# A change to a kernel

A Trainium2 kernel in raw Bass. Each change is traced through the code before it is run; then its result is given, and at the end why.

## The inputs

From the reference program:

~~~python
kernel_name = 'mk_hybrid_d2_jaxref_r8_3f3c28'
~~~

The reference program's inputs, by name, type and shape:

~~~text
L0_attn_a_x: float32 [4, 1024, 128]
L0_attn_a_W_in: float32 [128, 128]
L0_attn_a_b_in: float32 [128]
L0_attn_a_log_A: float32 [16, 8]
L0_attn_a_B_p: float32 [16, 8]
L0_attn_a_C_p: float32 [16, 8]
L0_attn_a_W_out: float32 [128, 128]
L0_attn_a_b_out: float32 [128]
L0_attn_a_gamma: float32 [128]
L0_attn_a_beta: float32 [128]
L0_attn_b_Wq: float32 [128, 128]
L0_attn_b_bq: float32 [128]
L0_attn_b_Wk: float32 [128, 128]
L0_attn_b_bk: float32 [128]
L0_attn_b_Wv: float32 [128, 128]
L0_attn_b_bv: float32 [128]
L0_ffn_gate: float32 [128, 8]
L0_ffn_experts_w1: float32 [8, 128, 512]
L0_ffn_experts_w2: float32 [8, 512, 128]
L0_ffn_experts_w3: float32 [8, 128, 512]
L1_attn_a_Wq: float32 [128, 128]
L1_attn_a_bq: float32 [128]
L1_attn_a_Wk: float32 [128, 128]
L1_attn_a_bk: float32 [128]
L1_attn_a_Wv: float32 [128, 128]
L1_attn_a_bv: float32 [128]
L1_attn_a_Wp: float32 [128, 128]
L1_attn_a_bp: float32 [128]
L1_attn_a_rel_bias_table: float32 [32, 16]
L1_attn_b_w_qkv: float32 [128, 3072]
L1_attn_b_w_out: float32 [1024, 128]
L1_attn_b_ln_g: float32 [128]
L1_attn_b_ln_b: float32 [128]
L1_attn_b_mem_beta: float32 [1, 16, 1, 1]
L1_ffn_w_router: float32 [128, 4]
L1_ffn_w_v: float32 [4, 128, 1024]
L1_ffn_w_proj: float32 [4, 512, 128]
~~~

## The kernel

This version passes the check below. Parts that the changes do not touch are left out, as marked.

~~~python
from contextlib import ExitStack
import concourse.bass as bass
from concourse import mybir
F32 = mybir.dt.float32
U32 = mybir.dt.uint32
I32 = mybir.dt.int32
ALU = mybir.AluOpType
ACT = mybir.ActivationFunctionType
AX_X = mybir.AxisListType.X
P = 128
BATCH, SEQ = 4, 1024
NT = BATCH * SEQ // P
CT = 4
CHUNK = CT * P
NC_ = NT // CT
EPS = 1e-5
class Scope:
    def __init__(self, nc, ctx, prefix):
        self.nc, self.ctx, self.prefix, self.sems = nc, ctx, prefix, []
    def sb(self, name, shape, dt=F32):
        return self.ctx.enter_context(self.nc.sbuf_tensor(f"{self.prefix}_{name}", shape, dt))
    def ps(self, name, shape, dt=F32):
        return self.ctx.enter_context(self.nc.psum_tensor(f"{self.prefix}_{name}", shape, dt))
    def sem(self, name):
        self.sems.append(self.nc.alloc_semaphore(f"{self.prefix}_{name}"))
        return self.sems[-1]
    def clear(self):
        self.nc.clear_and_free_semaphores(self.sems)
        self.nc.all_engine_barrier()
class Chain:
    def __init__(self, eng, sem, base=0):
        self.eng, self.sem, self.base, self.n = eng, sem, base, 0
# ... lines 33 to 47 left out
def tile_of(t, n):
    return t[:, bass.ds(n, 1), :].rearrange("p a d -> p (a d)")
def some(k):
    return not isinstance(k, int) or k > 0
def load_and_constants(nc, g, x):
# ... lines 53 to 64 stand in the diff
            @block.gpsimd
            def _(pool):
                nc.gpsimd.memset(g.ident[:], 0.0).then_inc(zeroed, 1)
                nc.gpsimd.memset(g.eps[:], EPS)
                nc.gpsimd.memset(g.ones[:], 1.0)
                nc.gpsimd.iota(g.iota8[:], pattern=[[1, 8]], base=0, channel_multiplier=0,
                               allow_small_or_imprecise_dtypes=True)
# ... lines 72 to 79 stand in the diff
                last.then_inc(stats_done, 1)
                dve.wait_ge(stats_done, 1)
                for n in range(NT):
                    nc.vector.bn_aggr(g.MV[:, n, :], raw[:, n, :])
        s.clear()
class Norm:
    def __init__(self, nc, g, s, bufs=1):
        self.nc, self.g = nc, g
        self.std = s.sb("std", [P, NT])
        self.RS = s.sb("rstd", [P, NT])
        self.xn = s.sb("xn", [P, CT, P])
        self.std_ready, self.rs_ready = s.sem("std_ready"), s.sem("rs_ready")
    def act_std(self, act):
        self.nc.scalar.activation(self.std[:], self.g.MV[:, :, 1], ACT.Sqrt, bias=self.g.eps[:, 0:1]).then_inc(self.std_ready, 1)
# ... lines 94 to 106 left out
        last = nc.vector.bn_stats(raw[:, k, :], tile_of(g.X, c * CT + k))
    ch.link(last)
    for k in range(CT):
        last = nc.vector.bn_aggr(g.mv4[:, k, :], raw[:, k, :])
    ch.link(last)
    return nc.vector.tensor_copy(g.MV[:, bass.ds(c * CT, CT), :], g.mv4[:])
def ssm_layer(nc, g, w_in_t, b_in, log_a, b_p, c_p, w_out_t, b_out, gamma, beta):
    with ExitStack() as ctx:
# ... lines 115 to 128 left out
        loaded = s.sem("loaded")
# ... lines 130 to 135 left out
        with nc.Block() as block:
            @block.sync
            def _(sp):
                for dst, src in ((win[:], w_in_t), (wout[:], w_out_t),
                                 (cols[:, 0:1], b_in.rearrange("(p a) -> p a", a=1)),
                                 (cols[:, 1:2], log_a.rearrange("h (d a) -> (h d) a", a=1)),
                                 (cols[:, 2:3], b_p.rearrange("h (d a) -> (h d) a", a=1)),
                                 (cols[:, 3:4], c_p.rearrange("h (d a) -> (h d) a", a=1)),
                                 (rows[:, 0, :], gamma.partition_broadcast(P)),
                                 (rows[:, 1, :], beta.partition_broadcast(P))):
                    sp.dma_start(dst, src).then_inc(loaded, 16)
                for k in range(CT):
                    sp.dma_start(bo4[:, k, :], b_out.rearrange("(a n) -> a n", a=1)).then_inc(loaded, 16)
            @block.scalar
            def _(act):
                norm.act_std(act)
                act.wait_ge(loaded, 16 * 12)
                nc.scalar.activation(cols[:, 6:7], cols[:, 1:2], ACT.Exp).then_inc(e_ready, 1)
                act.wait_ge(consts_ready, 1)
                def incoming(c):
                    act.wait_ge(xn_turned, c + 1)
                    nc.scalar.activation(xt[:], ps_t[:], ACT.Copy).then_inc(xt_ready, 1)
                    act.wait_ge(h_ready, c + 1)
                    act.wait_ge(y_ready, c + 1)
                    nc.scalar.activation(bh[:], ps_h[:], ACT.Identity, bias=cols[:, 5:6], scale=cols[:, 2:3]).then_inc(bh_ready, 1)
                def outgoing(c):
                    act.wait_ge(mv_ready, c + 1)
                    nc.scalar.activation(so[:], mv[:, :, 1], ACT.Sqrt, bias=g.eps[:, 0:1]).then_inc(so_ready, 1)
                incoming(0)
                with act.Fori(1, NC_) as c:
                    incoming(c)
                    outgoing(c - 1)
                outgoing(NC_ - 1)
            @block.tensor
            def _(pe):
                pe.wait_ge(consts_ready, 1)
                with pe.Fori(0, NC_ // 2) as i:
                    for u in range(2):
                        c = i * 2 + u
                        pe.wait_ge(xn_ready, c + 1)
                        for k in range(CT):
                            last = nc.tensor.transpose(ps_t[:, k * P:k * P + P], norm.xn[:, k, :], g.ident[:])
                        last.then_inc(xn_turned, 1)
                        pe.wait_ge(xt_ready, c + 1)
                        pe.wait_ge(y_ready, c + 1)
                        nc.tensor.matmul(ps_h[:], win[:], xt[:], start=True, stop=True).then_inc(h_ready, 1)
                        pe.wait_ge(y_ready, c + 2)
                        pe.wait_ge(o_used, c + 1)
                        nc.tensor.matmul(ps_o[:].rearrange("p a b -> p (a b)"), g.ones[0:1, :], bo4[:].rearrange("p a b -> p (a b)"), start=True, stop=False, skip_group_check=True)
                        for k in range(CT):
                            last = nc.tensor.matmul(ps_o[:, k, :], y[:, u, k * P:k * P + P], woc[:], start=False, stop=True, skip_group_check=True)
                        last.then_inc(o_ready, 1)
            @block.vector
            def _(dve):
# ... lines 190 to 233 left out
                norm.dve_rows(NC_ - 1).then_inc(xn_ready, 1)
                outgoing(NC_ - 2)
# ... lines 236 to 242 stand in the diff
    TOKENS = NT * P
    HALF = 12582912.0
    with ExitStack() as ctx:
        s = Scope(nc, ctx, name)
# ... lines 247 to 256 left out
        earlier = s.sb("earlier", [P, P])
# ... lines 258 to 273 left out
        now, then = s.sb("now", [P, 2, 1], U32), s.sb("then", [P, 2, 1], U32)
# ... lines 275 to 283 left out
        ps = s.ps("ps", [P, 8, 512])
        ps_l = ps[:, 6, 0:NT * E].rearrange("p (t e) -> p t e", e=E)
        ps_rank, ps_count = (ps[:, i, 0:NT * E].rearrange("p (t e) -> p t e", e=E) for i in (0, 1))
        names = ("std_ready", "ready", "made", "xn_ready", "xn_stored0", "xn_stored1", "xn_turned", "xt_ready", "lg_ready",
                 "gap_ready", "ex_ready", "hots_ready", "ranks_ready", "oh_ready", "ohs_ready", "values_ready", "oh_used", "table_ready", "chain", "combine_chain",
                 "picked", "xs_loaded0", "xs_loaded1", "x_turned", "xst_ready", "gu_ready", "silu_ready", "hid_ready", "h_turned", "ht_ready",
                 "y_ready", "y_copied", "y_stored0", "y_stored1", "y_loaded0", "y_loaded1", "y_loaded2", "y_loaded3", "weighted", "combined")
        S = {n: s.sem(n) for n in names}
# ... lines 292 to 301 stand in the diff
                    for r in range(top):
                        sp.dma_start(got[:, buf, r], y_rows[bass.ds(c * CHUNK + r * TOKENS, CHUNK), :].rearrange("(k p) d -> p k d", p=P)).then_inc(S[f"y_loaded{buf}"], 16)
                for buf in range(4):
                    load(buf, buf)
                for buf in range(4):
                    sp.wait_ge(S["combined"], buf + 1)
                    load(4 + buf, buf)
            @block.gpsimd
            def _(pool):
                approx = dict(allow_small_or_imprecise_dtypes=True)
                nc.gpsimd.memset(earlier[:], 1.0).then_inc(S["made"], 1)
                pool.wait_ge(S["made"], 1)
# ... lines 314 to 350 left out
            def _(act):
# ... lines 352 to 390 left out
            def _(pe):
# ... lines 392 to 485 left out
            def _(dve):
# ... lines 487 to 572 left out
                def pick(n, par):
# ... lines 574 to 637 left out
def landmark_layer(nc, g, wq, bq, wk, bk, wv, bv):
    TB = SEQ // P
# ... lines 640 to 643 left out
    with ExitStack() as ctx:
# ... lines 645 to 647 left out
        brow = s.sb("brow", [1, 3, P])
# ... lines 649 to 653 left out
        bias = s.sb("bias", [P, 3 * P])
# ... lines 655 to 659 left out
        loaded, made, chain, spread = (s.sem(n) for n in ("loaded", "made", "chain", "spread"))
# ... lines 661 to 668 left out
        with nc.Block() as block:
            @block.sync
            def _(sp):
                for i, (m, b) in enumerate(((wq, bq), (wk, bk), (wv, bv))):
                    sp.dma_start(w[:, i, :], m).then_inc(loaded, 16)
                    sp.dma_start(brow[:, i, :], b.rearrange("(a n) -> a n", a=1)).then_inc(loaded, 16)
            @block.gpsimd
            def _(pool):
                nc.gpsimd.memset(avg[:], 1.0 / RUN).then_inc(made, 1)
                pool.wait_ge(made, 1)
                nc.gpsimd.affine_select(out=avg[:], in_=avg[:], compare_op=ALU.is_ge, fill=0.0, base=RUN * WIN,
                                        pattern=[[-RUN, WIN + LM]], channel_multiplier=1).then_inc(made, 1)
# ... lines 681 to 686 stand in the diff
                def copy_xt(b, h):
                    act.wait_ge(turned, b * 2 + h + 1)
                    nc.scalar.activation(xt[:, h, :], ps_t[:].rearrange("p a b -> p (a b)"), ACT.Copy).then_inc(copied, 1)
                def sequence(b, last):
                    for t in range(TB + 2):
                        n = b * TB + t
                        if t < TB:
# ... lines 694 to 697 left out
                            nc.scalar.activation(eq[:, t % 4, :], ps_qkv[:, t % 4, 0:P], ACT.Exp, bias=nmx[:, t, 0:1], accum_out=sums[:, t, 0:1]).then_inc(exp_ready, 1)
# ... lines 699 to 710 left out
            def _(pe):
# ... lines 712 to 764 left out
            def _(dve):
# ... lines 766 to 817 left out
                with dve.Fori(0, BATCH - 1) as b:
# ... lines 819 to 825 stand in the diff
    KD = NP * NP * D
    KM = KD + NP
    G4 = 4
    NG = H // G4
    U = BATCH * NG
    SCALE = 1.0 / D ** 0.5
    NEG = -1.0e30
    W2 = 2 * P
    BF = mybir.dt.bfloat16
# ... lines 835 to 842 left out
    def span(q4, kt):
        lo, hi = max(kt * P, q4 * CHUNK), q4 * CHUNK + CHUNK
        return lo, min(max(kt * P + W2, lo), hi), hi
    def idle(*_):
# ... lines 847 to 853 stand in the diff
            for h in range(2):
                project(0, side, h, n)
                n += 1
            for part in range(4):
                split(0, side, part)
# ... lines 859 to 922 left out
        gather_y(U - 1, n)
        turn_y(BATCH - 1, n + 1)
        out(BATCH - 1, n + 2)
# ... lines 926 to 937 stand in the diff
        rot = s.sb("rot", [P, 2, CHUNK])
        full = s.sb("full", [P, SEQ])
        piece = s.sb("piece", [P, NP, SEQ], BF)
        stacks = s.sb("stacks", [KM, 3, 2, G4, SEQ], BF)
        vp = s.sb("vp", [P, 2, TB, H, D + 1])
# ... lines 943 to 965 stand in the diff
        rot_ready, full_ready = s.sem("rot_ready"), s.sem("full_ready")
# ... lines 967 to 970 left out
        slot_filled, slot_free = s.sem("slot_filled"), [s.sem("slot_free0"), s.sem("slot_free1")]
# ... lines 972 to 974 left out
        def slot(n):
            return ps[:, 2 * (n % 2):2 * (n % 2) + 2, :]
# ... lines 977 to 979 left out
            return S0 + i % NSB
# ... lines 981 to 995 stand in the diff
                        k, ready = made[part]
                        sp.wait_ge(ready, b * 2 + side + 1)
                        sp.dma_start(dram_piece[b % 2, side, k].rearrange("d h t -> h d t"), piece[:, k, :]).then_inc(pieces_stored[side], 16)
                def stack(u):
                    b, gr = u // NG, u % NG
                    for side in range(2):
                        sp.wait_ge(pieces_stored[side], (b + 1) * NP * 16)
                    if u >= 3:
                        sp.wait_ge(st_ready, (u - 2) * NS)
                    for side in range(2):
                        for a in range(NP):
                            rows = stacks[a * NP * D:(a + 1) * NP * D, u % 3, side]
                            if side == 0:
                                src = dram_piece[b % 2, 0, a, :, gr * G4:gr * G4 + G4, :].unsqueeze(0).to_broadcast([NP, D, G4, SEQ])
                                sp.dma_start(rows, src).then_inc(stacks_loaded[u % 3], 16)
                            else:
                                src = dram_piece[b % 2, 1, :, :, gr * G4:gr * G4 + G4, :]
                                sp.dma_start(rows, src).then_inc(stacks_loaded[u % 3], 16)
                def lower(u, n):
# ... lines 1015 to 1051 stand in the diff
                    act.wait_ge(xt_ready, b + 1)
                    act.sem_inc(slot_free[n % 2], 1)
                def split(b, side, part):
                    k = b * 2 + side
                    if part == 0:
                        act.wait_ge(full_ready, k * 2 + 2)
                        if k:
                            act.wait_ge(pieces_stored[1 - side], (k + 1) // 2 * NP * 16)
                        nc.scalar.activation(piece[:, 0, :], full[:], ACT.Copy).then_inc(piece1, 1)
                    if part == 2:
                        act.wait_ge(rest1, k + 1)
                        nc.scalar.activation(piece[:, 1, :], full[:], ACT.Copy).then_inc(piece2, 1)
                def values(b, n):
                    act.wait_ge(slot_filled, n + 1)
# ... lines 1066 to 1073 stand in the diff
                    for j in range(j0, j0 + 2):
                        i = u * NS + bi * G4 + j
# ... lines 1076 to 1083 stand in the diff
                    k = 2 * u + (bi > 1) - 1
# ... lines 1085 to 1087 left out
                    nc.scalar.activation(ysb[:, k % 2, :], ps[:, 7, :], ACT.Copy).then_inc(y_copied, 1)
                def turn_y(b, n):
                    act.wait_ge(slot_filled, n + 1)
                    nc.scalar.activation(oT, slot_row(n), ACT.Copy).then_inc(oT_ready, 1)
                    act.wait_ge(oT_ready, b + 1)
                    act.sem_inc(slot_free[n % 2], 1)
                walk(turn_x=turn_x, split=split, values=values, scores=scores, copy_y=copy_y, turn_y=turn_y)
            @block.tensor
            def _(pe):
# ... lines 1097 to 1109 stand in the diff
                    for k in range(TB):
                        last = nc.tensor.transpose(slot_row(n)[:, k * P:k * P + P], xn[:, k, :], g.ident[:])
                    last.then_inc(slot_filled, 1)
                def project(b, side, h, n):
# ... lines 1114 to 1117 left out
                    last.then_inc(slot_filled, 1)
                def values(b, n):
                    claim(n)
                    for h in range(2):
                        nc.tensor.matmul(slot(n)[:, h, :], g.ones[0:1, :], bc(brow[:, 0, :], CT), start=True, stop=False, skip_group_check=True)
                        for k in range(CT):
                            last = nc.tensor.matmul(slot(n)[:, h, k * P:k * P + P], xt[:, h * CHUNK + k * P:h * CHUNK + k * P + P], w[:, 4, :],
                                                    start=False, stop=True, skip_group_check=True)
                    last.then_inc(slot_filled, 1)
                def top(u, t, n):
# ... lines 1128 to 1135 left out
                    last.then_inc(slot_filled, 1)
                def lower(u, n):
                    pe.wait_ge(m_ready, u + 1)
                    claim(n)
                    nc.tensor.transpose(slot_row(n)[0:ROWS, 0:P], m_all[:], g.ident[:]).then_inc(slot_filled, 1)
                def scores(u, bi, j0):
                    q4, kt = blocks[bi]
                    lo, mid, hi = span(q4, kt)
# ... lines 1144 to 1150 stand in the diff
                        if i >= NSB:
                            pe.wait_ge(p_ready, i - NSB + 1)
                        last = nc.tensor.matmul(ps[:, tile_bank(i), lo - c0:hi - c0], stacks[:, u % 3, 1, j, kt * P:kt * P + P], stacks[:, u % 3, 0, j, lo:hi],
                                                start=True, stop=(lo == mid), skip_group_check=True)
                        if lo < mid:
                            for k in range(NP):
# ... lines 1157 to 1159 left out
                def products(u, bi):
                    u, bi = (u, bi - 1) if bi else (u - 1, NB - 1)
                    q4, kt = blocks[bi]
                    lo, _, hi = span(q4, kt)
# ... lines 1164 to 1174 left out
                def gather_y(u, n):
# ... lines 1176 to 1180 left out
                def turn_y(b, n):
# ... lines 1182 to 1185 left out
                    last.then_inc(slot_filled, 1)
                def out(b, n):
                    pe.wait_ge(oT_ready, b + 1)
                    claim(n)
                    for h in range(2):
                        nc.tensor.matmul(slot(n)[:, h, :], g.ones[0:1, :], bc(brow[:, 1, :], CT), start=True, stop=False, skip_group_check=True)
                        for k in range(CT):
                            last = nc.tensor.matmul(slot(n)[:, h, k * P:k * P + P], oT[:, h * CHUNK + k * P:h * CHUNK + k * P + P], w[:, 5, :],
                                                    start=False, stop=True, skip_group_check=True)
                    last.then_inc(slot_filled, 1)
                walk(turn_x=turn_x, project=project, values=values, top=top, lower=lower, scores=scores, products=products,
                     gather_y=gather_y, turn_y=turn_y, out=out)
            @block.vector
# ... lines 1199 to 1209 stand in the diff
                def turn_x(b, n):
                    if b:
                        dve.wait_ge(xt_ready, b)
                    for k in range(TB):
                        t = b * TB + k
                        last = nc.vector.tensor_scalar(xn[:, k, :], g.X[:, t, :], g.MV[:, t, 0:1], norm_rs[:, t:t + 1], ALU.subtract, ALU.mult)
                    last.then_inc(xn_ready, 1)
                def project(b, side, h, n):
                    k = b * 4 + side * 2 + h
                    tt = slice(h * CHUNK, h * CHUNK + CHUNK)
                    dve.wait_ge(slot_filled, n + 1)
                    for i in range(2):
                        last = nc.vector.scalar_tensor_tensor(rot[:, i], slot(n)[:, i, :], bcol[:, 2 * side + i:2 * side + i + 1], cs[:, i, tt], ALU.add, ALU.mult)
                    last.then_inc(slot_free[n % 2], 1)
                    dve.wait_ge(slot_free[n % 2], n // 2 + 1)
# ... lines 1225 to 1228 left out
                def split(b, side, part):
                    k = b * 2 + side
                    if part == 1:
                        dve.wait_ge(piece1, k + 1)
                        nc.vector.tensor_tensor(full[:], full[:], piece[:, 0, :], ALU.subtract).then_inc(rest1, 1)
                    if part == 3:
# ... lines 1235 to 1253 stand in the diff
                    lo = max(qt - 1, 0) * P
                    hi = qt * P + P
                    if lo:
                        nc.vector.tensor_reduce(m_far[:, u % 2, t:t + 1], slot_row(n)[:, 0:lo], AX_X, ALU.max)
                    nc.vector.tensor_tensor_reduce(spill[:, n % 2, 0:hi - lo], slot_row(n)[:, lo:hi], bias_q[:, h, W2 - (hi - lo):W2], 1.0, NEG,
                                                   ALU.add, ALU.max, m_near[:, u % 2, t:t + 1]).then_inc(slot_free[n % 2], 1)
                    if t >= ROWS - 2:
                        dve.wait_ge(slot_free[n % 2], n // 2 + 1)
                def join(u):
# ... lines 1263 to 1265 left out
                def lower(u, n):
# ... lines 1267 to 1276 left out
                def gather_y(u, n):
# ... lines 1278 to 1283 left out
                    nc.vector.tensor_tensor(yy[:, :, gr * G4 * D:gr * G4 * D + G4 * D].rearrange("p t (j d) -> p t j d", d=D),
                                            turned[:, :, :, 0:D], yrs[:].unsqueeze(3).to_broadcast([P, TB, G4, D]), ALU.mult).then_inc(yy_ready, 1)
                    dve.wait_ge(yy_ready, u + 1)
                    dve.sem_inc(slot_free[n % 2], 1)
                def out(b, n):
                    dve.wait_ge(slot_filled, n + 1)
# ... lines 1290 to 1292 left out
                    dve.sem_inc(slot_free[n % 2], 1)
                    for k in range(TB):
                        last = nc.vector.bn_stats(raw[:, k, :], g.X[:, b * TB + k, :])
                    ch.link(last)
                    for k in range(TB):
# ... lines 1298 to 1304 stand in the diff
    W = SEQ // SEG
    QH = 4
    NQ = H // QH
    PB = QH // 2
    SCALE = D ** -0.5
    E1 = D + 1
    STEPS = NQ * 8
    with ExitStack() as ctx:
# ... lines 1313 to 1315 left out
        wv_s = s.sb("wv", [P, H * D])
        wo = s.sb("wo", [P, H // 2, P])
        lncol = s.sb("lncol", [P, 2])
        cs = s.sb("cs", [P, 2, SEG])
        mask = s.sb("mask", [P, SEG])
        gate = s.sb("gate", [P, 3, H])
# ... lines 1322 to 1333 left out
        s1, s2 = s.sb("s1", [P, QH, SEG]), s.sb("s2", [P, QH, SEG])
        pe_, pt = s.sb("pe_", [P, QH, SEG]), s.sb("pt", [P, 2, QH, SEG])
# ... lines 1336 to 1348 left out
        S = {n: s.sem(n) for n in names}
# ... lines 1350 to 1353 left out
        def segment(w, project, recall, update, turn, add, first=False, last=False):
# ... lines 1355 to 1370 left out
        with nc.Block() as block:
            @block.sync
            def _(sp):
                for i, m in enumerate((wq, wq_sw, wk, wk_sw)):
                    sp.dma_start(w4[:, i], m.rearrange("d (n f) -> d n f", f=P)).then_inc(S["loaded"], 16)
                sp.dma_start(wv_s[:], wv).then_inc(S["loaded"], 16)
                sp.dma_start(wo[:], w_out.rearrange("(n f) d -> f n d", f=P)).then_inc(S["loaded"], 16)
                sp.dma_start(lncol[:, 0:1], ln_g.rearrange("(p a) -> p a", a=1)).then_inc(S["loaded"], 16)
                sp.dma_start(lncol[:, 1:2], ln_b.rearrange("(p a) -> p a", a=1)).then_inc(S["loaded"], 16)
                sp.dma_start(cs[:], rope).then_inc(S["loaded"], 16)
                sp.dma_start(gate[:, 0, :], mem_beta.rearrange("a h b c -> (a h b c)").partition_broadcast(P)).then_inc(S["loaded"], 16)
            @block.gpsimd
            def _(pool):
# ... lines 1384 to 1398 left out
                def project(w, q, k):
# ... lines 1400 to 1410 left out
                def update(w, q, k):
                    if q == 0 and some(w):
                        pool.wait_ge(S["ot_ready"], w)
                    pool.wait_ge(S["m2_ready"], k + 1)
                    nc.gpsimd.tensor_tensor(oo[:, q * QH * D:(q + 1) * QH * D].rearrange("p (h d) -> p h d", h=QH), m1[:, q % 2], m2[:], ALU.add).then_inc(S["o_ready"], 1)
# ... lines 1416 to 1421 left out
            def _(act):
# ... lines 1423 to 1432 left out
                def project(w, q, k):
# ... lines 1434 to 1463 left out
            def _(pe):
                def project(w, q, k):
# ... lines 1466 to 1513 left out
                def update(w, q, k):
                    r = q % 2
                    if isinstance(k, int) and k == W * NQ - 1:
                        pe.wait_ge(S["mem_ready"], k)
                    else:
                        pe.wait_ge(S["sk_copied"], k + 2)
                    pe.wait_ge(S["ue_ready"], k + 1)
                    for h in range(QH):
                        half, c = slice(D * (h % 2), D * (h % 2) + D), h // 2 * BATCH * D
                        last = nc.tensor.matmul(b_up[half, c:c + BATCH * D], skt[:, q, h // 2, half], uu_e[:, r, h].rearrange("p b d -> p (b d)"), start=True, stop=True, skip_group_check=True)
                    last.then_inc(S["upd_ready"], 1)
                    pe.wait_ge(S["pte_ready"], k + 1)
                    if some(k):
                        pe.wait_ge(S["m2_ready"], k)
                    for h in range(QH):
                        last = nc.tensor.matmul(b_pv[:, h * D:h * D + D], pt_e[:, r, h].rearrange("p b t -> p (b t)"), vt[:, q, h, :], start=True, stop=True)
                    last.then_inc(S["pv_ready"], 1)
# ... lines 1531 to 1556 left out
            def _(dve):
# ... lines 1558 to 1567 left out
                def project(w, q, k, ch):
# ... lines 1569 to 1673 left out
                    ch.link(dve_new_stats(nc, dve, g, raw, c, ch))
# ... lines 1675 to 1680 stand in the diff
        g = Globals()
        g.X = s.sb("x", [P, NT, P])
        g.MV, g.mv4 = s.sb("mv", [P, NT, 2]), s.sb("mv4", [P, CT, 2])
        g.ident, g.ones = s.sb("ident", [P, P]), s.sb("ones", [P, P])
# ... lines 1685 to 1691 stand in the diff
        g.weights_loaded = s.sem("weights_loaded")
        def load_weights(sp):
            for dst, src in ((gate[:], a["L0_ffn_gate"]), (w1[:], a["L0_ffn_experts_w1"].rearrange("e h i -> h e i")),
                             (w3[:], a["L0_ffn_experts_w3"].rearrange("e h i -> h e i")),
                             (w2[:], a["L0_ffn_experts_w2"].rearrange("e (b i) h -> i e b h", i=P))):
# ... lines 1697 to 1732 stand in the diff
            @block.sync
            def _(sp):
                sp.dma_start(out.rearrange("b (n p) d -> p (b n) d", p=P), g.X[:]).then_inc(g.stored, 16)
                sp.wait_ge(g.stored, 16)
def shape_constants():
    import math
    import numpy as np
    T, D = 1024, 8
# ... lines 1741 to 1743 left out
    rope = np.stack([np.tile(np.concatenate([cos, cos]), (16, 1)), np.tile(np.concatenate([-sin, sin]), (16, 1))], 1)
# ... lines 1745 to 1749 left out
    pick = np.zeros((33, 2, 384), np.float32)
    for u in range(384):
        for side, n in ((0, u - 128), (1, 255 - u)):
# ... lines 1753 to 1775 left out
    for i, side in enumerate("qk"):
# ... lines 1777 to 1792 left out
~~~

## The check

Each version is built for the chip and then run in the instruction-level simulator with its race detector on. The run must end, and the outputs must be finite and agree with the reference within bounds. A version can fail by a data race, a semaphore race, a deadlock, NaN or inf, wrong values, a read of memory that it has not written, or a refusal by the build. The simulator fills memory that was never written with NaN and refuses most reads of bytes that still belong to an earlier tile.

## Change 1, to the kernel above

~~~diff
--- before.py
+++ after.py
@@ -53,12 +53,16 @@
     with ExitStack() as ctx:
         s = Scope(nc, ctx, "init")
         raw = s.sb("raw", [P, NT, 6])
+        ps = s.ps("ps", [16, 2, 512])
         x_loaded, zeroed = s.sem("x_loaded"), s.sem("zeroed")
+        table_loaded, table_ended, buckets_ready = s.sem("table_loaded"), s.sem("table_ended"), s.sem("buckets_ready")
         stats_done = s.sem("stats_done")
         with nc.Block() as block:
             @block.sync
             def _(sp):
                 xs = x.rearrange("b (n p) d -> p (b n) d", p=P)
+                sp.dma_start(g.ca.table[0:32, :], g.ca.table_in).then_inc(table_loaded, 16)
+                sp.dma_start(g.ca.pick, g.ca.pick_in).then_inc(table_loaded, 16)
                 for c in range(NC_):
                     sp.dma_start(g.X[:, CT * c:CT * c + CT, :], xs[:, CT * c:CT * c + CT, :]).then_inc(x_loaded, 16)
                 g.load_weights(sp)
@@ -72,8 +76,18 @@
                 pool.wait_ge(zeroed, 1)
                 nc.gpsimd.affine_select(out=g.ident[:], in_=g.ident[:], compare_op=ALU.not_equal, fill=1.0,
                                         base=0, pattern=[[-1, P]], channel_multiplier=1)
+            @block.tensor
+            def _(pe):
+                pe.wait_ge(table_loaded, 32)
+                pe.wait_ge(table_ended, 1)
+                for a in range(2):
+                    last = nc.tensor.matmul(ps[:, a, 0:384], g.ca.table[:], g.ca.pick[:, a * 384:a * 384 + 384], start=True, stop=True)
+                last.then_inc(buckets_ready, 1)
             @block.vector
             def _(dve):
+                nc.vector.memset(g.ca.table[32:33, :], 1.0).then_inc(table_ended, 1)
+                dve.wait_ge(buckets_ready, 1)
+                nc.vector.tensor_copy(g.ca.bias_rows, ps[:, :, 0:384])
                 dve.wait_ge(x_loaded, 16 * NC_)
                 for n in range(NT):
                     last = nc.vector.bn_stats(raw[:, n, :], g.X[:, n, :])
@@ -236,7 +250,7 @@
                 scan(NC_ - 1, 1)
                 outgoing(NC_ - 1)
         s.clear()
-def expert_layer(nc, g, name, experts, top, weights, gate_w, up_g, up_u, down):
+def expert_layer(nc, g, name, experts, top, weights, gate_w, up_g, up_u, down, early=lambda sp: None, late=lambda sp: None):
     IB = 4
     E = experts
     SLOTS = top * NT + E
@@ -292,10 +306,12 @@
         with nc.Block() as block:
             @block.sync
             def _(sp):
+                early(sp)
                 with sp.Fori(0, NC_ // 2) as i:
                     for par in range(2):
                         hold(sp, S["xn_ready"], i * 2 + (par + 1))
                         sp.dma_start(xn_rows[bass.ds((i * 2 + par) * CHUNK, CHUNK), :].rearrange("(k p) d -> p k d", p=P), xn[:, par]).then_inc(S[f"xn_stored{par}"], 16)
+                late(sp)
                 for par in range(2):
                     sp.wait_ge(S[f"y_stored{par}"], SLOTS // 2 * 16)
                 def load(c, buf):
@@ -681,6 +697,8 @@
                 pool.wait_ge(made, 2)
                 nc.gpsimd.affine_select(out=avg[:], in_=avg[:], compare_op=ALU.is_ge, fill=0.0, base=RUN - 1 - RUN * WIN,
                                         pattern=[[RUN, WIN + LM]], channel_multiplier=-1).then_inc(made, 1)
+                pool.wait_ge(made, 3)
+                g.ca.split_bias(pool)
             @block.scalar
             def _(act):
                 norm.act_std(act)
@@ -819,7 +837,7 @@
                     sequence(b, False)
                 sequence(BATCH - 1, True)
         s.clear()
-def causal_layer(nc, g, wq, bq, wk, bk, wv, bv, wp, bp, table, wq_sw, bq_sw, wk_sw, bk_sw, rope, onehot):
+def causal_layer(nc, g):
     H, D = 16, 8
     TB = SEQ // P
     NP = 3
@@ -847,7 +865,7 @@
         pass
     def walk(turn_x=idle, project=idle, split=idle, values=idle, stack=idle, top=idle, join=idle, lower=idle,
              scores=idle, products=idle, copy_y=idle, gather_y=idle, turn_y=idle, out=idle):
-        n = 1
+        n = 0
         turn_x(0, n)
         n += 1
         for side in range(2):
@@ -926,12 +944,7 @@
     with ExitStack() as ctx:
         s = Scope(nc, ctx, "ca")
         norm_std, norm_rs = s.sb("std", [P, NT]), s.sb("rstd", [P, NT])
-        w = s.sb("w", [P, 6, P])
-        bcol = s.sb("bcol", [P, 4])
-        brow = s.sb("brow", [1, 2, P])
-        cs = s.sb("cs", [P, 2, SEQ])
-        bias_q = s.sb("bias_q", [P, H, W2])
-        bias_kp = s.sb("bias_kp", [P, NP, H, W2], BF)
+        w, bcol, brow, cs, bias_q, bias_kp, pt = g.ca.w, g.ca.bcol, g.ca.brow, g.ca.cs, g.ca.bias_q, g.ca.bias_kp, g.ca.pt
         ident_bf = s.sb("ident_bf", [P, P], BF)
         xn = s.sb("xn", [P, TB, P])
         xt = s.sb("xt", [P, SEQ])
@@ -943,23 +956,15 @@
         m_near, m_far, m_all = s.sb("m_near", [P, 2, ROWS]), s.sb("m_far", [P, 2, ROWS]), s.sb("m_all", [P, ROWS])
         m_rest, m_piece = s.sb("m_rest", [ROWS, P]), s.sb("m_piece", [ROWS, NP, P], BF)
         spill = s.sb("spill", [P, 2, W2])
-        pt = s.sb("pt", [P, 8, CHUNK])
         ysb, yrs = s.sb("ysb", [P, 2, CHUNK]), s.sb("yrs", [P, TB, G4])
         yy = s.sb("yy", [P, TB, P])
         oT = xn[:].rearrange("p a b -> p (a b)")
         raw, mv8 = s.sb("raw", [P, TB, 6]), s.sb("mv8", [P, TB, 2])
-        table_sb = s.sb("table", [33, H])
-        bias_k = pt[:].rearrange("p a (b n) -> p (a b) n", b=2)
-        pick_sb = pt[0:33, 0:2, :].rearrange("p a b -> p (a b)")[:, 0:768]
-        bias_rows = pt[0:H, 2:4, 0:384]
         zero_row = pt[0:1, 4, :]
         ps = s.ps("ps", [P, 8, 512])
-        dram_bias = nc.dram_tensor("scratch_bias", (2, H, 384), F32).ap()
-        dram_toeplitz = nc.dram_tensor("scratch_toeplitz", (2, H, P, W2), F32).ap()
         dram_piece = nc.dram_tensor("scratch_piece", (2, 2, NP, D, H, SEQ), BF).ap()
-        table_loaded, loaded, bias_made, bias_stored, bias_loaded = (s.sem(n) for n in ("table_loaded", "loaded", "bias_made", "bias_stored", "bias_loaded"))
-        bias1, bias_rest1, bias2, bias_split, ident_ready = (s.sem(n) for n in ("bias1", "bias_rest1", "bias2", "bias_split", "ident_ready"))
-        wide_made, std_ready, rs_ready = s.sem("wide_made"), s.sem("std_ready"), s.sem("rs_ready")
+        ident_ready = s.sem("ident_ready")
+        std_ready, rs_ready = s.sem("std_ready"), s.sem("rs_ready")
         filled, zeroed = s.sem("filled"), s.sem("zeroed")
         chain = s.sem("chain")
         xn_ready, xt_ready = s.sem("xn_ready"), s.sem("xt_ready")
@@ -981,15 +986,6 @@
         with nc.Block() as block:
             @block.sync
             def _(sp):
-                sp.dma_start(table_sb[0:32, :], table).then_inc(table_loaded, 16)
-                sp.dma_start(pick_sb, onehot).then_inc(table_loaded, 16)
-                for i, m in enumerate((wq, wq_sw, wk, wk_sw, wv, wp)):
-                    sp.dma_start(w[:, i, :], m).then_inc(loaded, 16)
-                for i, m in enumerate((bq, bq_sw, bk, bk_sw)):
-                    sp.dma_start(bcol[:, i:i + 1], m.rearrange("(p a) -> p a", a=1)).then_inc(loaded, 16)
-                sp.dma_start(cs[:], rope).then_inc(loaded, 16)
-                for i, m in enumerate((bv, bp)):
-                    sp.dma_start(brow[:, i, :], m.rearrange("(a n) -> a n", a=1)).then_inc(loaded, 16)
                 def split(b, side, part):
                     made = {0: (0, piece1), 2: (1, piece2), 3: (2, piece3)}
                     if part in made:
@@ -1015,37 +1011,21 @@
                     sp.wait_ge(mp_ready, u + 1)
                     for k in range(NP):
                         sp.dma_start(stacks[KD + k:KD + k + 1, u % 3, 0], m_piece[:, k, :]).then_inc(mp_loaded, 16)
-                sp.wait_ge(bias_made, 2)
-                sp.dma_start(dram_bias.rearrange("a h n -> h a n"), bias_rows).then_inc(bias_stored, 16)
-                sp.wait_ge(bias_stored, 16)
-                for side, offset in ((1, P - 1), (0, P)):
-                    sp.dma_start(dram_toeplitz[side], bass.AP(dram_bias.tensor, side * H * 384 + offset, [[384, H], [-1, P], [1, W2]])).then_inc(bias_stored, 16)
-                sp.wait_ge(bias_stored, 48)
-                sp.wait_ge(zeroed, 1)
-                for bias, side in ((bias_q, 1), (bias_k, 0)):
-                    sp.dma_start(bias[:], dram_toeplitz[side].rearrange("h p w -> p h w")).then_inc(bias_loaded, 16)
-                sp.wait_ge(filled, 6)
+                sp.wait_ge(filled, 4)
                 walk(split=split, stack=stack, lower=lower)
             @block.gpsimd
             def _(pool):
                 nc.gpsimd.memset(zero_row, 0.0).then_inc(filled, 1)
-                pool.wait_ge(filled, 1)
-                nc.gpsimd.memset(table_sb[32:33, :], 1.0).then_inc(filled, 1)
                 for k in range(3):
-                    pool.wait_ge(filled, 2 + k)
+                    pool.wait_ge(filled, 1 + k)
                     nc.gpsimd.memset(stacks[64:KM, k, 1], 1.0).then_inc(filled, 1)
+                pool.wait_ge(filled, 4)
+                nc.gpsimd.memset(vp[:, :, :, :, D:D + 1], 1.0).then_inc(filled, 1)
                 pool.wait_ge(filled, 5)
-                nc.gpsimd.memset(vp[:, :, :, :, D:D + 1], 1.0).then_inc(filled, 1)
-                pool.wait_ge(filled, 6)
                 nc.gpsimd.memset(m_far[:], NEG).then_inc(filled, 1)
             @block.scalar
             def _(act):
                 nc.scalar.activation(norm_std[:], g.MV[:, :, 1], ACT.Sqrt, bias=g.eps[:, 0:1]).then_inc(std_ready, 1)
-                def split_bias():
-                    act.wait_ge(bias_loaded, 32)
-                    nc.scalar.activation(bias_kp[:, 0], bias_k, ACT.Copy).then_inc(bias1, 1)
-                    act.wait_ge(bias_rest1, 1)
-                    nc.scalar.activation(bias_kp[:, 1], bias_k, ACT.Copy).then_inc(bias2, 1)
                 def turn_x(b, n):
                     act.wait_ge(slot_filled, n + 1)
                     nc.scalar.activation(xt[:], slot_row(n), ACT.Copy).then_inc(xt_ready, 1)
@@ -1066,8 +1046,6 @@
                     nc.scalar.activation(vp[:, b % 2, :, :, 0:D], slot(n).rearrange("p a (t h d) -> p (a t) h d", t=CT, d=D), ACT.Copy).then_inc(vp_ready, 1)
                     act.wait_ge(vp_ready, b + 1)
                     act.sem_inc(slot_free[n % 2], 1)
-                    if b == 0:
-                        split_bias()
                 def scores(u, bi, j0):
                     lo, mid, hi = span(*blocks[bi])
                     c0 = blocks[bi][0] * CHUNK
@@ -1076,8 +1054,6 @@
                         act.wait_ge(st_ready, i + 1)
                         if i >= 8:
                             act.wait_ge(pv_done, i - 7)
-                        if i == 0:
-                            act.wait_ge(bias_split, 1)
                         nc.scalar.activation(pt[:, i % 8, lo - c0:hi - c0], ps[:, tile_bank(i), lo - c0:hi - c0], ACT.Exp, scale=SCALE).then_inc(p_ready, 1)
                 def copy_y(u, bi):
                     q4 = 1 if bi == 1 else 0
@@ -1097,13 +1073,9 @@
                 def claim(n):
                     if n >= 2:
                         pe.wait_ge(slot_free[n % 2], n // 2)
-                pe.wait_ge(table_loaded, 16 * 2)
-                pe.wait_ge(filled, 2)
-                for a in range(2):
-                    last = nc.tensor.matmul(ps[0:H, a, 0:384], table_sb[:, :], pick_sb[:, a * 384:a * 384 + 384], start=True, stop=True)
-                last.then_inc(slot_filled, 1)
+                pe.wait_ge(filled, 1)
                 nc.tensor.matmul(ps[:, 7, :], g.ones[0:1, :], zero_row, start=True, stop=True).then_inc(zeroed, 1)
-                pe.wait_ge(loaded, 16 * 13)
+                pe.wait_ge(g.ca.loaded, 16 * 13)
                 def turn_x(b, n):
                     pe.wait_ge(xn_ready, b + 1)
                     claim(n)
@@ -1144,7 +1116,7 @@
                     c0 = q4 * CHUNK
                     if bi == 0 and j0 == 0:
                         pe.wait_ge(mp_loaded, (u + 1) * 16 * NP)
-                        pe.wait_ge(bias_split, 1)
+                        pe.wait_ge(g.ca.bias_split, 4)
                         pe.wait_ge(ident_ready, 1)
                     for j in range(j0, j0 + 2):
                         i = u * NS + bi * G4 + j
@@ -1199,11 +1171,6 @@
             def _(dve):
                 ch = Chain(dve, chain)
                 nc.vector.tensor_copy(ident_bf[:], g.ident[:]).then_inc(ident_ready, 1)
-                dve.wait_ge(slot_filled, 1)
-                nc.vector.tensor_copy(bias_rows[:, 0, :], ps[0:H, 0, 0:384]).then_inc(bias_made, 1)
-                nc.vector.tensor_copy(bias_rows[:, 1, :], ps[0:H, 1, 0:384]).then_inc(bias_made, 1)
-                dve.wait_ge(bias_made, 2)
-                dve.sem_inc(slot_free[0], 1)
                 dve.wait_ge(std_ready, 1)
                 nc.vector.reciprocal(norm_rs[:], norm_std[:]).then_inc(rs_ready, 1)
                 dve.wait_ge(rs_ready, 1)
@@ -1235,19 +1202,12 @@
                         dve.wait_ge(piece2, k + 1)
                         dve.wait_ge(rest1, k + 1)
                         nc.vector.tensor_tensor(piece[:, 2, :], full[:], piece[:, 1, :], ALU.subtract).then_inc(piece3, 1)
-                def values(b, n):
-                    if b == 0:
-                        dve.wait_ge(bias1, 1)
-                        nc.vector.tensor_tensor(bias_k, bias_k, bias_kp[:, 0], ALU.subtract).then_inc(bias_rest1, 1)
-                        dve.wait_ge(bias2, 1)
-                        dve.wait_ge(bias_rest1, 1)
-                        nc.vector.tensor_tensor(bias_kp[:, 2], bias_k, bias_kp[:, 1], ALU.subtract).then_inc(bias_split, 1)
                 def top(u, t, n):
                     j, qt = t // TB, t % TB
                     h = u % NG * G4 + j
                     if t == 0 and u == 0:
-                        dve.wait_ge(bias_loaded, 32)
-                        dve.wait_ge(filled, 7)
+                        dve.wait_ge(g.ca.bias_loaded, 32)
+                        dve.wait_ge(filled, 6)
                     if t == 0 and u >= 2:
                         dve.wait_ge(m_ready, u - 1)
                     dve.wait_ge(slot_filled, n + 1)
@@ -1298,7 +1258,7 @@
                         last = nc.vector.bn_aggr(mv8[:, k, :], raw[:, k, :])
                     ch.link(last)
                     ch.link(nc.vector.tensor_copy(g.MV[:, b * TB:b * TB + TB, :], mv8[:]))
-                walk(turn_x=turn_x, project=project, split=split, top=top, values=values, join=join, lower=lower, gather_y=gather_y, out=out)
+                walk(turn_x=turn_x, project=project, split=split, top=top, join=join, lower=lower, gather_y=gather_y, out=out)
         s.clear()
 def memory_layer(nc, g, wq, wq_sw, wk, wk_sw, wv, w_out, ln_g, ln_b, mem_beta, rope):
     H, D, SEG = 16, 64, 32
@@ -1675,6 +1635,49 @@
         s.clear()
 class Globals:
     pass
+class CausalTables:
+    def __init__(self, nc, s, a):
+        H, W2, NP = 16, 2 * P, 3
+        BF = mybir.dt.bfloat16
+        self.nc, self.a = nc, a
+        self.w, self.bcol, self.brow = s.sb("ca_w", [P, 6, P]), s.sb("ca_bcol", [P, 4]), s.sb("ca_brow", [1, 2, P])
+        self.cs = s.sb("ca_cs", [P, 2, SEQ])
+        self.bias_q, self.bias_kp = s.sb("ca_bias_q", [P, H, W2]), s.sb("ca_bias_kp", [P, NP, H, W2], BF)
+        self.table = s.sb("ca_table", [33, H])
+        self.pt = s.sb("ca_pt", [P, 8, CHUNK])
+        self.bias_k = self.pt[:].rearrange("p a (b n) -> p (a b) n", b=2)
+        self.pick = self.pt[0:33, 0:2, :].rearrange("p a b -> p (a b)")[:, 0:768]
+        self.bias_rows = self.pt[0:H, 2:4, 0:384]
+        self.dram_bias = nc.dram_tensor("scratch_bias", (2, H, 384), F32).ap()
+        self.dram_toeplitz = nc.dram_tensor("scratch_toeplitz", (2, H, P, W2), F32).ap()
+        self.loaded, self.bias_stored, self.bias_loaded, self.bias_split = (s.sem(n) for n in ("ca_loaded", "ca_bias_stored", "ca_bias_loaded", "ca_bias_split"))
+        self.table_in, self.pick_in = a["L1_attn_a_rel_bias_table"], a["buckets"]
+    def fetch(self, sp):
+        H, W2 = 16, 2 * P
+        name = lambda n: self.a["L1_attn_a_" + n]
+        for i, m in enumerate(("Wq", "Wq_swapped", "Wk", "Wk_swapped", "Wv", "Wp")):
+            sp.dma_start(self.w[:, i, :], name(m)).then_inc(self.loaded, 16)
+        for i, m in enumerate(("bq", "bq_swapped", "bk", "bk_swapped")):
+            sp.dma_start(self.bcol[:, i:i + 1], name(m).rearrange("(p a) -> p a", a=1)).then_inc(self.loaded, 16)
+        sp.dma_start(self.cs[:], self.a["rope_a"]).then_inc(self.loaded, 16)
+        for i, m in enumerate(("bv", "bp")):
+            sp.dma_start(self.brow[:, i, :], name(m).rearrange("(a n) -> a n", a=1)).then_inc(self.loaded, 16)
+        sp.dma_start(self.dram_bias.rearrange("a h n -> h a n"), self.bias_rows).then_inc(self.bias_stored, 16)
+        sp.wait_ge(self.bias_stored, 16)
+        for side, offset in ((1, P - 1), (0, P)):
+            sp.dma_start(self.dram_toeplitz[side], bass.AP(self.dram_bias.tensor, side * H * 384 + offset, [[384, H], [-1, P], [1, W2]])).then_inc(self.bias_stored, 16)
+        sp.wait_ge(self.bias_stored, 48)
+        for bias, side in ((self.bias_q[:], 1), (self.bias_k, 0)):
+            sp.dma_start(bias, self.dram_toeplitz[side].rearrange("h p w -> p h w")).then_inc(self.bias_loaded, 16)
+    def split_bias(self, pool):
+        pool.wait_ge(self.bias_loaded, 32)
+        self.nc.gpsimd.tensor_copy(self.bias_kp[:, 0], self.bias_k).then_inc(self.bias_split, 1)
+        pool.wait_ge(self.bias_split, 1)
+        self.nc.gpsimd.tensor_tensor(self.bias_k, self.bias_k, self.bias_kp[:, 0], ALU.subtract).then_inc(self.bias_split, 1)
+        pool.wait_ge(self.bias_split, 2)
+        self.nc.gpsimd.tensor_copy(self.bias_kp[:, 1], self.bias_k).then_inc(self.bias_split, 1)
+        pool.wait_ge(self.bias_split, 3)
+        self.nc.gpsimd.tensor_tensor(self.bias_kp[:, 2], self.bias_k, self.bias_kp[:, 1], ALU.subtract).then_inc(self.bias_split, 1)
 def build(nc, a, out):
     with ExitStack() as ctx:
         s = Scope(nc, ctx, "g")
@@ -1685,7 +1688,8 @@
         g.eps, g.iota8 = s.sb("eps", [P, 1]), s.sb("iota8", [P, 8])
         g.stored = s.sem("stored")
         E0, E1 = a["L0_ffn_gate"].shape[1], a["L1_ffn_w_router"].shape[1]
-        first_weights, later_weights = ctx.enter_context(ExitStack()), ctx.enter_context(ExitStack())
+        tables, first_weights, later_weights = (ctx.enter_context(ExitStack()) for _ in range(3))
+        g.ca = CausalTables(nc, Scope(nc, tables, "t"), a)
         s0 = Scope(nc, first_weights, "w0")
         w1, w3, w2 = (s0.sb(n, sh) for n, sh in (("w1", [P, E0, 512]), ("w3", [P, E0, 512]), ("w2", [P, E0, 4, P])))
         gate = s0.sb("gate", [P, E0])
@@ -1697,36 +1701,36 @@
                 sp.dma_start(dst, src).then_inc(g.weights_loaded, 16)
         g.load_weights = load_weights
         later = {}
-        def load_later_weights():
+        def place_later_weights():
             s1 = Scope(nc, later_weights, "w1")
-            wv, wp, router = (s1.sb(n, sh) for n, sh in (("wv", [P, E1, 1024]), ("wproj", [P, E1, 4, P]), ("router", [P, E1])))
-            later.update(wv=wv, wp=wp, router=router)
-            with nc.Block() as block:
-                @block.sync
-                def _(sp):
-                    for dst, src in ((router[:], a["L1_ffn_w_router"]), (wv[:], a["L1_ffn_w_v"].rearrange("e d h -> d e h")),
-                                     (wp[:], a["L1_ffn_w_proj"].rearrange("e (b i) d -> i e b d", i=P))):
-                        sp.dma_start(dst, src).then_inc(g.weights_loaded, 16)
+            later.update((n, s1.sb(n, sh)) for n, sh in (("wv", [P, E1, 1024]), ("wp", [P, E1, 4, P]), ("router", [P, E1])))
+        def load_later_weights(sp):
+            wv, wp, router = later["wv"], later["wp"], later["router"]
+            for dst, src in ((router[:], a["L1_ffn_w_router"]), (wv[:], a["L1_ffn_w_v"].rearrange("e d h -> d e h")),
+                             (wp[:], a["L1_ffn_w_proj"].rearrange("e (b i) d -> i e b d", i=P))):
+                sp.dma_start(dst, src).then_inc(g.weights_loaded, 16)
         load_and_constants(nc, g, a["L0_attn_a_x"])
-        def l0_experts(name):
-            expert_layer(nc, g, name, E0, 2, 16 * 4, gate, lambda e: tile_of(w1, e), lambda e: tile_of(w3, e), lambda e, j: tile_of(w2[:, :, j, :], e))
-        def l1_experts(name):
+        def l0_experts(name, late=lambda sp: None):
+            expert_layer(nc, g, name, E0, 2, 16 * 4, gate, lambda e: tile_of(w1, e), lambda e: tile_of(w3, e), lambda e, j: tile_of(w2[:, :, j, :], e), late=late)
+        def l1_experts(name, early=lambda sp: None):
             wv, wp, router = later["wv"], later["wp"], later["router"]
-            expert_layer(nc, g, name, E1, 1, 16 * 7, router, lambda e: tile_of(wv[:, :, 0:512], e), lambda e: tile_of(wv[:, :, 512:1024], e), lambda e, j: tile_of(wp[:, :, j, :], e))
+            expert_layer(nc, g, name, E1, 1, 16 * 7, router, lambda e: tile_of(wv[:, :, 0:512], e), lambda e: tile_of(wv[:, :, 512:1024], e), lambda e, j: tile_of(wp[:, :, j, :], e), early=early)
         layers = [
             lambda: ssm_layer(nc, g, *(a["L0_attn_a_" + n] for n in ("W_in", "b_in", "log_A", "B_p", "C_p", "W_out", "b_out", "gamma", "beta"))),
-            lambda: l0_experts("ffn0"),
+            lambda: l0_experts("ffn0", late=g.ca.fetch),
             lambda: landmark_layer(nc, g, *(a["L0_attn_b_" + n] for n in ("Wq", "bq", "Wk", "bk", "Wv", "bv"))),
             lambda: l0_experts("ffn1"),
-            lambda: causal_layer(nc, g, *(a["L1_attn_a_" + n] for n in ("Wq", "bq", "Wk", "bk", "Wv", "bv", "Wp", "bp", "rel_bias_table", "Wq_swapped", "bq_swapped", "Wk_swapped", "bk_swapped")), a["rope_a"], a["buckets"]),
-            lambda: l1_experts("ffn2"),
+            lambda: causal_layer(nc, g),
+            lambda: l1_experts("ffn2", load_later_weights),
             lambda: memory_layer(nc, g, a["wq_halves"], a["wq_swapped"], a["wk_halves"], a["wk_swapped"], a["wv"], *(a["L1_attn_b_" + n] for n in ("w_out", "ln_g", "ln_b", "mem_beta")), a["rope_b"]),
             lambda: l1_experts("ffn3"),
         ]
         for n in range(len(layers)):
             if n == 4:
                 first_weights.close()
-                load_later_weights()
+            if n == 5:
+                tables.close()
+                place_later_weights()
             layers[n]()
         later_weights.close()
         with nc.Block() as block:
~~~

### Trace

1. Hunks in order.
- Init: adds `ps` [16,2,512] (2 banks), three semaphores, two DMAs into `g.ca.table` and `g.ca.pick`, a PE block, and a DVE memset and copy to `g.ca.bias_rows`.
- `expert_layer`: `early(sp)` and `late(sp)` hooks on the sync queue.
- Landmark: Pool adds `wait_ge(made, 3)` and `split_bias`.
- `causal_layer`: two arguments; `walk` starts at `n = 0`; tables come from `g.ca`; bias construction, `bias_split` waits on ACT, DVE `values` and the first `slot_free[0]` increment go; `filled` is renumbered.
- `CausalTables`: owns buffers, 4 semaphores, `fetch`, `split_bias`.
- `build`: a third stack; later weights are placed at n == 5 and loaded in ffn2.

2. Init operands. Is every byte of the matmul written? `g.ca.table[0:32, :]` comes by DMA, row 32 by `memset(g.ca.table[32:33, :], 1.0)`, `pick` covers pt[0:33, 0:2] flattened to 768 columns. PE waits `table_loaded` 32, the full count of two DMAs, and `table_ended` 1. Output `ps[:, a, 0:384]` is 16 partitions by 384 fp32, 1536 B, inside bank a. Both matmuls have start=True. Inputs are complete.

3. Init copy. DVE waits `buckets_ready` 1, on the second matmul; the Trainium skill's TensorE page says matmuls complete in program order, so bank 0 is done too. One copy reads [16,2,384] across two banks, fp32 to SBUF; shapes agree with `pt[0:H, 2:4, 0:384]`. `pick` lies in pt columns 0:2 and `bias_rows` in 2:4, so nothing overlaps. Can DVE and PE wait on each other? The memset comes before the DVE wait, and the table DMAs head the sync queue. No cycle.

4. Does `fetch` see the copied `bias_rows`? It runs in ffn0; between stand the end of the init block, `s.clear()` with `all_engine_barrier()`, and the whole ssm layer. DVE also runs 32 bn_stats, a stats semaphore and its wait after that copy. Ordered.

5. `fetch` counts. `loaded`: 6 + 4 + 1 + 2 = 13 DMAs, 208; PE waits `16 * 13`. `bias_stored`: one DMA, wait 16; two more, wait 48. The single DMA is complete before the others start, so no partial sum can pass either wait. Then `bias_q` and `bias_k` loads, `bias_loaded` reaching 32. The `bias_k` load overwrites `bias_rows` and `pick`: the `bias_rows` read finished at 16, and the `pick` read was in init. The old wait on `zeroed` guarded `zero_row`; that memset now happens layers later.

6. Can `fetch` stall ffn0? It stands after the `xn_stored` loop, and its waits are only on its own DMAs, which need no engine. The sync queue then reaches `y_stored`. The stores that raise `xn_stored` are already issued. The ffn0 clear touches only ffn0's `self.sems`, so a table load still in flight keeps its semaphore.

7. `split_bias` on Pool. Landmark's `made` goes 1, 2, 3 and the new wait is 3. It then waits `bias_loaded` 32, and the four steps wait 1, 2, 3 between them: copy to kp0, bias_k -= kp0, copy to kp1, kp2 = bias_k - kp1. Each read of a prior result is fenced. All operands are SBUF, [P,16,256], so the PSUM ban on Pool is not met. The split is the same arithmetic as the removed ACT/DVE code, and any rounding in kp0 is absorbed by the residual. Final `bias_split` is 4; PE waits 4.

8. Numbering with `n = 0`. First trip: turn_x uses n=0, banks 0-1, claim skipped; PE sets `slot_filled` 1, ACT waits n + 1 = 1 and increments `slot_free[0]` to 1. Project n=1: banks 2-3, DVE waits 2, `slot_free[1]` becomes 1, then waits 1//2 + 1 = 1. Project n=2: claim waits `slot_free[0]` 1, which turn_x supplies; afterward 2 = 2//2 + 1. A middle even n = 40: claim waits 20, from uses 0..38, twenty of them. Last: `gather_y(U-1, n)`, n+1, n+2 keep the rule. Formerly the bias matmul was use 0, with its own fill and free; both are removed together. `spill[:, n % 2]` follows the same parity in consecutive uses.

9. `filled`. Pool: zero_row 1; loop waits 1, 2, 3 and increments to 2, 3, 4; wait 4, vp gives 5; wait 5, m_far gives 6. PE waits 1 for zero_row. Sync waits 4: all three stacks memsets are done before DMAs write rows 64 to 71 of side 1. DVE waits 6, so m_far and vp are done. Is the vp ones column ordered for PE? Sync no longer covers it (4, not 5), but DVE's 6 precedes `m_ready`, which PE waits in `lower` before the scores and their products. Closed by `pe.wait_ge(m_ready, u + 1)`. Hidden waits on `filled` cannot be checked.

10. `pt` reuse in causal. Does ACT's exp into pt column 4 at i = 4 race with the zero matmul reading `zero_row`? ACT waits `st_ready` i + 1, incremented by a later matmul on PE; matmuls complete in order. Pool's memset of zero_row follows its own `split_bias` with a barrier between. The removed ACT wait on `bias_split` guarded the bias_k readers, now finished in landmark. Nothing waits `zeroed` in the printed lines, which is harmless.

11. DVE in causal: `bias_q` is read after `g.ca.bias_loaded` 32. `bcol` and `cs` are read after `slot_filled`, which PE gives after `g.ca.loaded` 208. No removed name appears in printed lines.

12. Later weights. At n == 5 causal has cleared with a barrier, tables close, then the weights are placed; `early(sp)` issues three DMAs before any sync wait. `weights_loaded` goes 64 to 112 = 16 * 7, the amount ffn2 is given. The waiting line is hidden, but it must already cover loads issued with no wait. `later.update` receives name and tensor pairs, and "wp" matches the lookup.

13. Space. Tables: 3072 + 16 + 1024 + 8192 + 16384 + 24576 + 64 + 16384 = 69712 B live through the first five layers. Causal loses the later weights, so it shrinks. For ssm, ffn0, landmark and ffn1 the growth is real, beside 6144 B per L0 expert and 16 KiB of X. At eight experts about 75 KB would remain for a layer; printed expert buffers (`xn`, a four-deep `got`) take about 20 KB. The rest is hidden, so no total can be formed. Stack order is tables, then first weights, and first weights close first: nested properly.

14. Weighing. Counts, parity and fences all agree. The riskiest new access is Pool's in-place rewrite of `bias_k` inside shared `pt`, closed by `bias_loaded` 32 before it and the landmark barrier after it. What remains is unseen SBUF totals in the early layers, then hidden waits. The forecast is that the version passes, with a space refusal the main alternative.

Verdict before the run: it passes the check (chance of passing: 84 in 100).

### Result

The version passed the check. It also gave the right result on a Trainium2 chip.

## Why change 1 passed

A near version failed with a data race:

~~~text
RaceCondition: Serialization hazard (Pool instruction with Q7 core 2 writing SBUF partitions 32-47 then Pool instruction with Q7 core 0 writing SBUF partitions 32-47): the earlier instruction is Pool instruction #7 and engine Pool is only synchronized with Pool instructions through #4 when the current instruction issues; two Q7 cores both reading, or both writing, the same 16 SBUF partitions at the same time can corrupt data and hang the Pool engine (seen on trn2 hardware). Make the Pool engine wait for the earlier instruction's completion before it issues the current one.
Earlier instruction:
[cut]
~~~

From that version to this one:

~~~diff
--- before.py
+++ after.py
@@ -56,5 +56,5 @@
         ps = s.ps("ps", [16, 2, 512])
         x_loaded, zeroed = s.sem("x_loaded"), s.sem("zeroed")
-        table_loaded, buckets_ready = s.sem("table_loaded"), s.sem("buckets_ready")
+        table_loaded, table_ended, buckets_ready = s.sem("table_loaded"), s.sem("table_ended"), s.sem("buckets_ready")
         stats_done = s.sem("stats_done")
         with nc.Block() as block:
@@ -72,8 +72,7 @@
                 nc.gpsimd.memset(g.eps[:], EPS)
                 nc.gpsimd.memset(g.ones[:], 1.0)
-                nc.gpsimd.memset(g.ca.table[32:33, :], 1.0).then_inc(zeroed, 1)
                 nc.gpsimd.iota(g.iota8[:], pattern=[[1, 8]], base=0, channel_multiplier=0,
                                allow_small_or_imprecise_dtypes=True)
-                pool.wait_ge(zeroed, 2)
+                pool.wait_ge(zeroed, 1)
                 nc.gpsimd.affine_select(out=g.ident[:], in_=g.ident[:], compare_op=ALU.not_equal, fill=1.0,
                                         base=0, pattern=[[-1, P]], channel_multiplier=1)
@@ -81,5 +80,5 @@
             def _(pe):
                 pe.wait_ge(table_loaded, 32)
-                pe.wait_ge(zeroed, 2)
+                pe.wait_ge(table_ended, 1)
                 for a in range(2):
                     last = nc.tensor.matmul(ps[:, a, 0:384], g.ca.table[:], g.ca.pick[:, a * 384:a * 384 + 384], start=True, stop=True)
@@ -87,4 +86,5 @@
             @block.vector
             def _(dve):
+                nc.vector.memset(g.ca.table[32:33, :], 1.0).then_inc(table_ended, 1)
                 dve.wait_ge(buckets_ready, 1)
                 nc.vector.tensor_copy(g.ca.bias_rows, ps[:, :, 0:384])
~~~

The place that could most easily have broken is the one-row memset at partition 32. Here it is `nc.vector.memset(g.ca.table[32:33, :], 1.0).then_inc(table_ended, 1)`, off Pool, and PE takes it through `pe.wait_ge(table_ended, 1)`.

The near version issued it with `nc.gpsimd.memset` straight after three full-height Pool memsets, before any Pool wait. The rule comes from the message: a Pool instruction whose Q7 core 2 writes partitions 32-47, followed by one whose core 0 writes them, needs a completion wait between them. Cores count from the operand's start partition, so a write starting at 32 uses core 0 there, while a write starting at 0 uses core 2. The message numbers only #7 and #4; the earlier instruction is likely the `g.ones` or `g.eps` memset. `pool.wait_ge(zeroed, 2)` stood after the row write, too late to order it behind them.

The kernel before the change had this memset on Pool too, in `causal_layer`, protected by `pool.wait_ge(filled, 1)` before it and the `filled` wait after it. The remaining Pool writes starting at 64 in `causal_layer`, `stacks[64:KM, k, 1]`, keep such waits, now from 1 to 4. `split_bias` uses operands starting at partition 0 and waits between steps.

The trace in hindsight. The forecast was right. Steps 5, 7, 8 and 9 decided it: DMA counts, the Pool fences, the shift to `n = 0` and the `filled` values all recount correctly, as do 69712 B and 6144 B per expert. 

The trace is incomplete: step 2 credits row 32 to the memset without asking why its engine matters, and step 14 ranks the `bias_k` rewrite as riskiest. The Q7 core overlap is nowhere considered, though step 9's chain contains the waits that avoid it.

Step 13 rested on left-out buffers; step 12's wait and step 9's `walk` order are unseen too. The passing run settles the space doubt for the build, and the order of the weights wait as far as the check sees it.

To carry over. When a Pool write starting at a nonzero partition is moved beside other Pool instructions, count its Q7 cores from that start and check for a completion wait or an explicit drain against each neighbour that also writes the same 16 partitions through another core.
